# A change to a kernel

A Trainium2 kernel in raw Bass. Each change is traced through the code before it is run; then its result is given, and at the end why.

## The inputs

From the reference program:

~~~python
kernel_name = 'mk_macaron_d1_jaxref_r8_f81ab6'
~~~

The reference program's inputs, by name, type and shape:

~~~text
L0_attn_x: float32 [2, 1024, 128]
L0_attn_ln_g: float32 [2, 128]
L0_attn_ln_b: float32 [2, 128]
L0_attn_W_in: float32 [2, 256, 128]
L0_attn_b_in: float32 [2, 256]
L0_attn_W_h: float32 [2, 128, 128]
L0_attn_b_h: float32 [2, 128]
L0_attn_W_out: float32 [2, 128, 128]
L0_attn_b_out: float32 [2, 128]
L0_ffn_gate_w: float32 [8, 128]
L0_ffn_expert_gate: float32 [8, 352, 128]
L0_ffn_expert_up: float32 [8, 352, 128]
L0_ffn_expert_down: float32 [8, 128, 352]
L0_ffn_shared_gate: float32 [352, 128]
L0_ffn_shared_up: float32 [352, 128]
L0_ffn_shared_down: float32 [128, 352]
~~~

## The kernel

This version passes the check below. Parts that the changes do not touch are left out, as marked.

~~~python
from contextlib import ExitStack
import concourse.bass as bass
from concourse import mybir
F32 = mybir.dt.float32
F16 = mybir.dt.float16
U32 = mybir.dt.uint32
ALU = mybir.AluOpType
ACT = mybir.ActivationFunctionType
AX = mybir.AxisListType
P = 128
STEPS = 64
SEQS = 2
TOK = STEPS * SEQS
LAYERS = 2
EXPERTS = 8
FFNS = 1 + EXPERTS
START = 15
LAG = STEPS + 12
RING = 2 * STEPS
HALVES = 2 * STEPS
LEAD_HI, LEAD_LO = 3, 1
FIRST_SLOT = -10
BEHIND = 3
ROOM = 5.2
TAKEN = {8: 2, 10: 2.5, 11: 2, 15: 1.6, 21: 2, 23: 2.5, 24: 2, 27: 1.6, 36: 2, 39: 1.2, 43: 2, 46: 1.2}
DVE_BUSY = (13, 15, 25, 27, 39, 51)
EPS = 1e-5
GUARD = 1e-20
X_SCALE = 16.0
W_SCALE = 64.0
UNSCALE = 1.0 / (X_SCALE * W_SCALE)
H_SCALE = 16384.0
H_GRID = H_SCALE / 2048
ROUND = 1.5 * 2 ** 23 * H_GRID
SLOTS = 12
STATE = SEQS * SLOTS
COPIES = 4
C_STEP = 7
HI, LO = 5, 11
GATE, GATE_STEP, INVERSE = 3, 8, 8
FACTORS = (0.0, -1.0 / H_SCALE, H_SCALE / 2, 0.0, 1.0, 1.0, -1.0, 2.0 / H_SCALE, 0.0, -H_SCALE, -0.5, 0.0)
Z_SCALE = H_SCALE * W_SCALE
GATE_FLOOR = -1.0 + 2.0 ** -24
PIECES = 8
AT_IN1 = dict(stats_x=1, moments_x=2, y=10, gate0=26, gate1=27,
              inverse0=28, inverse1=36, inverse2=44, inverse3=45, inverse4=58, inverse5=62,
              inverse6=66, inverse7=69,
              rstd_x=3, rstd_y=4, biased=12, saved=40,
              turned=17, project_v=21, project_b=21, project_u=23, normed=14, affine=18, gate_tanh=24)
# ... lines 50 to 53 left out
AT_JOIN = dict(read_out=55, x=55)
AT_FFN = dict(
# ... lines 56 to 58 left out
           turned=87, logits=93, high=88, full=89, logits_copied=96),
    b=dict(stats=56, moments=57, normed=70, low=79, top_logit=83, total=93, inv_total=94,
           top_probs=98, top_index=100, inv_pair=107,
           rstd=58, exps=84, probs=95, pair=99, mix=108,
           turned=73, logits=79, high=74, full=75, logits_copied=82))
IN1 = dict(
    dve=["stats_x", "moments_x", "y", "gate0", "gate1", *(f"inverse{n}" for n in range(PIECES))],
    pool=["eps_x", "rstd_x", "var_y", "eps_y", "rstd_y", "biased", "saved"],
    pe=["turned", "projected"],
    act=["normed", "affine", "gate_tanh"])
IN2 = dict(
    dve=["y", "stats_y", "moments_y", "normed", "gate0", "inverse0", "gate1",
         *(f"inverse{n}" for n in range(1, PIECES))],
    pool=["biased", "eps_y", "rstd_y"],
    pe=["read_out", "turned", "projected"],
    act=["affine", "gate_tanh"])
JOIN = dict(dve=["x"], pool=[], pe=["read_out"], act=[])
FFN_IN = dict(
    dve=["stats", "moments", "normed", "top_logit", "total", "inv_total", "top_probs",
         "top_index", "inv_pair"],
    pool=["eps", "rstd", "shifted", "exps", "probs", "pair", "guarded", "weights", "index_f",
          "first", "second", "mix"],
    pe=["turned", "logits"],
    act=["high", "full", "logits_copied"])
class Window:
    def __init__(self, n):
        self.static = n
    def parity(self, d):
        return (self.static + d) % 2
    def tile(self, d):
        return self.static + d
    def active(self, d, tiles):
        return 0 <= self.static + d < tiles
    def count(self, per, d, c, layer=0):
        return max(per * (self.static + d) + c, 0)
class Stage:
    def __init__(self, steps, sems):
        self.steps, self.sem = steps, sems
    def past(self, win, eng, step, d):
        steps = self.steps[eng]
        return win.count(len(steps), d, steps.index(step) + 1)
def macaron(nc, x, ln_g, ln_b, w_in, b_in, b_vh, b_h_row, w_h, w_out, b_out, gate_w, expert_gate,
            expert_up, expert_down, shared_gate, shared_up, shared_down, out):
    T = x.shape[1]
    TILES = T // STEPS
    F = shared_down.shape[0]
    CHUNKS = -(-F // P)
    CH = [min(P, F - c * P) for c in range(CHUNKS)]
    JOBS = FFNS * CHUNKS
    FIRST, LAST = -2, TILES + 2
    with ExitStack() as ctx:
        def sb(name, shape, dt=F32):
            return ctx.enter_context(nc.sbuf_tensor(name, shape, dt))
        def sem(name):
            return ctx.enter_context(nc.semaphore(name))
# ... lines 114 to 136 left out
        x0 = [sb(f"x0_{q}", [TOK, P]) for q in range(2)]
        acc_a = [sb(f"acc_a{q}", [TOK, P]) for q in range(2)]
        x1 = [sb(f"x1_{q}", [TOK, P]) for q in range(2)]
        x2 = [sb(f"x2_{q}", [TOK, P]) for q in range(2)]
# ... lines 141 to 148 left out
        y1 = sb("y1", [TOK, P])
        hist = sb("hist", [P, (RING - LAG + 2 * (RING + RING - LAG) + STEPS) * STATE], F16)
        coef = [[sb(f"coef{l}{q}", [P, TOK, SLOTS]) for q in range(2)] for l in range(LAYERS)]
# ... lines 152 to 154 left out
        u_tanh = [sb(f"u_tanh{l}", [P, TOK]) for l in range(LAYERS)]
        xn = [sb(f"xn{l}", [TOK, P]) for l in range(LAYERS)]
        xaT = [sb(f"xaT{l}", [P, TOK]) for l in range(LAYERS)]
        st = {s: sb(f"st_{s}", [TOK, 6]) for s in ("x", "y0", "y1", "fa", "fb")}
        mv = {s: sb(f"mv_{s}", [TOK, 2]) for s in ("x", "y0", "y1", "fa", "fb")}
        ve = {s: sb(f"ve_{s}", [TOK, 1]) for s in ("x", "y0", "y1", "fa", "fb")}
        rs = {s: sb(f"rs_{s}", [TOK, 1]) for s in ("x", "y0", "y1", "fa", "fb")}
        fn = {h: sb(f"fn_{h}", [TOK, P]) for h in "ab"}
        fT = {h: sb(f"fT_{h}", [P, TOK]) for h in "ab"}
        rt = {h: {n: sb(f"rt_{n}_{h}", [TOK, w], U32 if n == "index" else F32)
                  for n, w in dict(logits=8, top=8, shifted=8, exps=8, total=1, inv=1, probs=8,
                                   ptop=8, index=8, pair=1, guarded=1, ipair=1, weights=2,
                                   index_f=2, first=8, second=8).items()} for h in "ab"}
        zb = [[ctx.enter_context(nc.psum_tensor(f"zb{l}{q}", [P, 512], F32)) for q in range(2)]
              for l in range(LAYERS)]
        gu = [ctx.enter_context(nc.psum_tensor(f"gu{q}", [P, 2, 2 * TOK], F32)) for q in range(2)]
        dn = [ctx.enter_context(nc.psum_tensor(f"dn{q}", [P, 512], F32)) for q in range(2)]
        w_loaded = sem("w_loaded")
        gw_loaded = sem("gw_loaded")
        G_PARTS = [(0, 1)] + [(e, min(e + 2, FFNS)) for e in range(1, FFNS, 2)]
        D_PARTS = [(0, 1)] + [(e, min(e + 4, FFNS)) for e in range(1, FFNS, 4)]
# ... lines 176 to 182 left out
        POOL_CONSTS = 5 + 2 + SLOTS + 6 + 4 + BEHIND + 2
        DVE_CONSTS = 13
# ... lines 185 to 196 left out
        def stage(name, steps):
            return Stage(steps, {e: sem(f"{name}_{e}") for e, s in steps.items() if s})
        in1, in2, join = stage("in1", IN1), stage("in2", IN2), stage("join", JOIN)
        ffn_in = {h: stage(f"ffn_in_{h}", FFN_IN) for h in "ab"}
        block = ctx.enter_context(nc.Block())
        def windows(run, first=FIRST):
            for n in range(first, LAST + 1):
                run(Window(n))
        def rnn_slot(win, k):
            g = win.static * STEPS + k // 2 - START
            return g if k % 2 == 0 and 0 <= g < T + LAG else None
        def layer_step(g, l):
            n = g - l * LAG
            return divmod(n, STEPS) if 0 <= n < T else None
        def h_count(g, l):
            return min(max(g - l * LAG, 0), T)
# ... lines 213 to 244 left out
        def jobs_at(win, k, at):
            for w in range(2):
                if halves(win, w):
                    for j in range(JOBS):
                        if at[j] == k - w * HALVES:
                            yield j, w, halves(win, w)
        def products_at(win, k):
            for w in range(2):
                if halves(win, w) and k % 2 == 0:
                    for j in range(JOBS):
                        passes = [p for p in range(6) if 2 * product_slots[j][p] == k - w * HALVES]
                        for g in range(2):
                            if [p for p in passes if p // 3 == g]:
                                yield j, w, halves(win, w), g, [p % 3 for p in passes if p // 3 == g]
        def splits_at(win, k, lead):
            if win.static in (-2, -1):
                for e in range(FFNS):
                    if begin[max(e * CHUNKS - lead, 0)] == k + (win.static + 1) * HALVES:
                        yield e
        def wide(win, w, e):
            n = win.static + w
            return 0 <= n <= TILES or n == TILES + 1 and e < FFNS // 2 + 1
        def halves(win, w):
            return [(h, d) for h, d in (("a", w + 1), ("b", w - 3)) if win.active(d, TILES)]
        def span(on):
            return slice(0 if on[0][0] == "a" else TOK, 2 * TOK if on[-1][0] == "b" else TOK)
        def at_step(buf, t):
            return buf[:, SEQS * t:SEQS * (t + 1), :].rearrange("p s c -> p (s c)")
        def place(g, l):
            return (l * RING + (g - l * LAG) % RING) * STATE
        def states(g, on, slot):
            at = place(g, on[0])
            step = place(g, 1) - at if len(on) > 1 else STATE
            return hist[:, at:at + len(on) * step].rearrange("p (l x) -> p l x", l=len(on))[:, :, slot:STATE:SLOTS]\
                .unsqueeze(3).to_broadcast([P, len(on), SEQS, COPIES])
        cols = {"a": slice(0, TOK), "b": slice(TOK, 2 * TOK)}
        rows = [slice(e * F + c * P, e * F + c * P + CH[c]) for e in range(FFNS) for c in range(CHUNKS)]
        @block.sync
        def _(sp):
            def window(win):
                d = 2
                if win.active(d, TILES):
                    sp.wait_ge(acc_done["a"], win.count(FFNS, 0, 1))
                    sp.wait_ge(ffn_in["a"].sem["dve"], ffn_in["a"].past(win, "dve", "normed", d - 1))
                    for s in range(SEQS):
                        t = win.tile(d)
                        src = x[s, bass.ds(t * STEPS, STEPS), :]
                        sp.dma_start(x0[win.parity(d)][s:TOK:SEQS, :], src)\
                          .then_inc(x_loaded, 16)
                d = -3
                if win.active(d, TILES):
                    sp.wait_ge(acc_done["b"], win.count(FFNS, d, FFNS))
                    sp.wait_ge(out_stored, win.count(32, d, 0))
                    for s in range(SEQS):
                        t = win.tile(d)
                        dst = out[s, bass.ds(t * STEPS, STEPS), :]
                        sp.dma_start(dst, acc_b[win.parity(d)][s:TOK:SEQS, :])\
                          .then_inc(out_stored, 16)
            window(Window(FIRST))
            sp.dma_start(gw[:], gate_w).then_inc(gw_loaded, 16)
            wd_v = wd[:].rearrange("p (e c) d -> p e c d", c=CHUNKS)
            def load_gate_up(n):
                a, b = G_PARTS[n]
                for g, shared, routed in ((0, shared_gate, expert_gate), (1, shared_up, expert_up)):
                    src = shared if n == 0 else routed[:, (a - 1) * F:(b - 1) * F]
                    sp.dma_start(w32[g][:, a * F:b * F], src).then_inc(g_loaded[n], 16)
# ... lines 311 to 341 left out
        def _(pool):
# ... lines 343 to 351 left out
            def recurrent_consts():
                for l in range(LAYERS):
                    pool.memset(hist[:, place(l * LAG - 1, l):place(l * LAG - 1, l) + STATE], 0.0).then_inc(consts_pool, 1)
                for slot, value in enumerate(FACTORS):
                    pool.memset(factors[:, slot:slot + 1], value).then_inc(consts_pool, 1)
                for q in range(2):
                    pool.memset(feed[q][:], 0.0).then_inc(consts_pool, 1)
                pool.wait_ge(consts_pool, 5 + 2 + SLOTS + 2)
                for q in range(2):
                    for slot, value in ((4, ROUND), (5, -ROUND)):
                        pool.memset(feed[q][:, :, :, slot], value).then_inc(consts_pool, 1)
            def gate_consts(n):
                l, q = divmod(n, 2)
                pool.tensor_copy(coef[l][q][:], factors[:].unsqueeze(1).to_broadcast([P, TOK, SLOTS]))\
                    .then_inc(consts_pool, 1)
            def token_consts():
                for q in range(BEHIND):
                    pool.memset(hidden[q][:, cols["b"]], 0.0).then_inc(consts_pool, 1)
                for q in range(2):
                    pool.memset(xs[q][:, :, cols["b"]], 0.0).then_inc(consts_pool, 1)
            def rstd(win, stg, name, d, moments, suffix=""):
                pool.wait_ge(stg.sem["dve"], stg.past(win, "dve", moments, d))
                pool.tensor_scalar(ve[name][:], mv[name][:, 1:2], EPS, None, ALU.add).then_inc(stg.sem["pool"], 1)
                pool.wait_ge(stg.sem["pool"], stg.past(win, "pool", "eps" + suffix, d))
                pool.tensor_tensor(rs[name][:], ve[name][:], minus_half[:], ALU.pow).then_inc(stg.sem["pool"], 1)
            def route(win, h, k, d, q):
                stg, r, at = ffn_in[h], rt[h], AT_FFN[h]
                if k == at["rstd"]:
                    rstd(win, stg, "f" + h, d, "moments")
                if k == at["exps"]:
                    pool.wait_ge(stg.sem["dve"], stg.past(win, "dve", "top_logit", d))
                    pool.tensor_scalar(r["shifted"][:], r["logits"][:], r["top"][:, 0:1], None,
                                       ALU.subtract).then_inc(stg.sem["pool"], 1)
                    pool.wait_ge(stg.sem["pool"], stg.past(win, "pool", "shifted", d))
                    pool.tensor_tensor(r["exps"][:], euler[:], r["shifted"][:], ALU.pow).then_inc(stg.sem["pool"], 1)
                if k == at["probs"]:
                    pool.wait_ge(stg.sem["dve"], stg.past(win, "dve", "inv_total", d))
                    pool.tensor_scalar(r["probs"][:], r["exps"][:], r["inv"][:], None, ALU.mult).then_inc(stg.sem["pool"], 1)
                if k == at["pair"]:
                    pool.wait_ge(stg.sem["dve"], stg.past(win, "dve", "top_probs", d))
                    pool.tensor_tensor(r["pair"][:], r["ptop"][:, 0:1], r["ptop"][:, 1:2], ALU.add).then_inc(stg.sem["pool"], 1)
                    pool.wait_ge(stg.sem["pool"], stg.past(win, "pool", "pair", d))
                    pool.tensor_scalar(r["guarded"][:], r["pair"][:], GUARD, None, ALU.add).then_inc(stg.sem["pool"], 1)
                if k == at["mix"]:
                    pool.wait_ge(stg.sem["dve"], stg.past(win, "dve", "inv_pair", d))
                    pool.tensor_scalar(r["weights"][:], r["ptop"][:, 0:2], r["ipair"][:], 0.5,
                                       ALU.mult, ALU.mult).then_inc(stg.sem["pool"], 1)
                    pool.tensor_copy(r["index_f"][:], r["index"][:, 0:2]).then_inc(stg.sem["pool"], 1)
                    pool.wait_ge(stg.sem["pool"], stg.past(win, "pool", "index_f", d))
                    for n, name in enumerate(("first", "second")):
                        pool.tensor_scalar(r[name][:], experts[:], r["index_f"][:, n:n + 1],
                                           r["weights"][:, n:n + 1], ALU.is_equal, ALU.mult).then_inc(stg.sem["pool"], 1)
                    pool.wait_ge(stg.sem["pool"], stg.past(win, "pool", "second", d))
                    pool.tensor_tensor(comb[h][q][:], r["first"][:], r["second"][:], ALU.add).then_inc(stg.sem["pool"], 1)
            def in_1(win, k, d):
                at = AT_IN1
                if k == at["rstd_x"]:
                    rstd(win, in1, "x", d, "moments_x", "_x")
                if k == at["rstd_y"]:
                    pool.wait_ge(in1.sem["pool"], in1.past(win, "pool", "rstd_x", d))
                    pool.tensor_scalar(mv["y0"][:, 1:2], mv["x"][:, 1:2], rs["x"][:, 0:1], rs["x"][:, 0:1],
                                       ALU.mult, ALU.mult).then_inc(in1.sem["pool"], 1)
                    pool.wait_ge(in1.sem["pool"], in1.past(win, "pool", "var_y", d))
                    pool.tensor_scalar(ve["y0"][:], mv["y0"][:, 1:2], EPS, None, ALU.add).then_inc(in1.sem["pool"], 1)
                    pool.wait_ge(in1.sem["pool"], in1.past(win, "pool", "eps_y", d))
                    pool.tensor_tensor(rs["y0"][:], ve["y0"][:], minus_half[:], ALU.pow).then_inc(in1.sem["pool"], 1)
                if k == at["biased"]:
                    pool.wait_ge(in1.sem["dve"], in1.past(win, "dve", "y", d))
                    pool.tensor_tensor(y0b[win.parity(d)][:], y0[:], bo[:, 0, :], ALU.add).then_inc(in1.sem["pool"], 1)
                if k == at["saved"]:
                    pool.wait_ge(in2.sem["pool"], in2.past(win, "pool", "biased", d - 2))
                    pool.tensor_tensor(x1[win.parity(d)][:], acc_a[win.parity(d)][:], bo[:, 1, :], ALU.add)\
                        .then_inc(in1.sem["pool"], 1)
            def in_2(win, k, d):
                at = AT_IN2
                if k == at["biased"]:
                    pool.wait_ge(in2.sem["dve"], in2.past(win, "dve", "y", d))
                    pool.wait_ge(in1.sem["pool"], in1.past(win, "pool", "saved", d))
                    pool.wait_ge(join.sem["dve"], join.past(win, "dve", "x", d - 2))
                    pool.tensor_tensor(y1b[win.parity(d)][:], y1[:], x1[win.parity(d)][:], ALU.add).then_inc(in2.sem["pool"], 1)
                if k == at["rstd_y"]:
                    rstd(win, in2, "y1", d, "moments_y", "_y")
            def window(win):
                for k in range(HALVES):
                    if win.static == -1:
                        if k == 0:
                            pool.wait_ge(w_loaded, 16 * 12)
                            recurrent_consts()
                        if k in (24, 40, 56, 72):
                            gate_consts((24, 40, 56, 72).index(k))
                        if k == 88:
                            token_consts()
                    if win.active(0, TILES):
                        in_1(win, k, 0)
                    if win.active(-1, TILES):
                        in_2(win, k, -1)
                    for h, d in (("b", -2), ("a", 2)):
                        if win.active(d, TILES):
                            route(win, h, k, d, win.parity(1))
            windows(window)
        @block.scalar
        def _(act):
            def split_high(e):
                for n, (a, b) in enumerate(G_PARTS):
                    if e == a:
                        act.wait_ge(g_loaded[n], 32)
                for g in range(2):
                    act.activation(w_hi[g][:, e * F:(e + 1) * F], w32[g][:, e * F:(e + 1) * F],
                                   ACT.Copy, scale=W_SCALE).then_inc(hi_made, 1)
            def recurrent_high():
                act.wait_ge(w_loaded, 16 * 12)
                act.activation(wh16[0][:], wh[:], ACT.Copy, scale=W_SCALE).then_inc(rnn_hi, 1)
                act.activation(wo16[0][:], wo[:], ACT.Copy, scale=W_SCALE).then_inc(rnn_hi, 1)
            def drive_in(win, stg, at, l, k, d):
                q = win.parity(d)
                if l == 0 and k == at["normed"]:
                    act.wait_ge(stg.sem["dve"], stg.past(win, "dve", "y", d))
                    act.wait_ge(stg.sem["pool"], stg.past(win, "pool", "rstd_y", d))
                    act.activation(xn[0][:], y0[:], ACT.Copy, scale=rs["y0"][:, 0:1]).then_inc(stg.sem["act"], 1)
                if k == at["affine"]:
                    act.wait_ge(stg.sem["pe"], stg.past(win, "pe", "turned", d))
                    act.activation(xaT[l][:], zb[l][q][:, 3 * TOK:4 * TOK], ACT.Identity,
                                       scale=lng[:, l:l + 1], bias=lnb[:, l:l + 1]).then_inc(stg.sem["act"], 1)
                if k == at["gate_tanh"]:
                    act.wait_ge(stg.sem["pe"], stg.past(win, "pe", "projected", d))
                    act.activation(u_tanh[l][:], zb[l][q][:, TOK:2 * TOK], ACT.Tanh, scale=0.5,
                                       bias=half_bu[:, l:l + 1]).then_inc(stg.sem["act"], 1)
            def ffn_input(win, h, k, d, bank):
                stg, at = ffn_in[h], AT_FFN[h]
                if k == at["high"]:
                    act.wait_ge(stg.sem["pe"], stg.past(win, "pe", "turned", d))
                    act.activation(xs[win.parity(1)][:, 0, cols[h]], bank[:, 3 * TOK:4 * TOK],
                                       ACT.Copy, scale=X_SCALE).then_inc(stg.sem["act"], 1)
                if k == at["full"]:
                    act.activation(fT[h][:], bank[:, 3 * TOK:4 * TOK], ACT.Copy).then_inc(stg.sem["act"], 1)
                if k == at["logits_copied"]:
                    act.wait_ge(stg.sem["pe"], stg.past(win, "pe", "logits", d))
                    act.activation(rt[h]["logits"][:], bank[:, 2 * TOK:2 * TOK + EXPERTS],
                                       ACT.Copy).then_inc(stg.sem["act"], 1)
            def window(win):
                if win.static == 0:
                    act.wait_ge(consts_dve, DVE_CONSTS)
                for k in range(HALVES):
                    for e in splits_at(win, k, LEAD_HI):
                        split_high(e)
                    if win.static == -1 and k == HALVES - 20:
                        recurrent_high()
                    g = rnn_slot(win, k)
                    for l in range(LAYERS):
                        if g is not None and layer_step(g, l):
                            d, t = layer_step(g, l)
                            act.wait_ge(z_ready[l], h_count(g, l) + 1)
                            z = zb[l][d % 2][:, SEQS * t:SEQS * (t + 1)]
                            c_slots = feed[g % 2][:, l, :, 1:C_STEP + 2:C_STEP]
                            act.activation(c_slots,
                                           z.unsqueeze(2).to_broadcast([P, SEQS, 2]), ACT.Tanh,
                                           scale=1.0 / Z_SCALE).then_inc(c_ready[l], 1)
                    for j, w, on in jobs_at(win, k, silu_at):
                        n, c = CH[j % CHUNKS], span(on)
                        act.wait_ge(gu_ready, win.count(JOBS, w + 1, j + 1))
                        act.activation(silu[win.parity(w + j)][0:n, c], gu[win.parity(w + j)][0:n, 0, c], ACT.Silu,
                                       scale=UNSCALE).then_inc(silu_ready, 1)
                    if win.active(0, TILES):
                        drive_in(win, in1, AT_IN1, 0, k, 0)
                    if win.active(-1, TILES):
                        drive_in(win, in2, AT_IN2, 1, k, -1)
                    if win.active(-2, TILES):
                        ffn_input(win, "b", k, -2, zb[1][win.parity(-2)])
                    if win.active(2, TILES):
                        ffn_input(win, "a", k, 2, zb[0][win.parity(1)])
            windows(window)
        @block.vector
        def _(dve):
            dve.memset(ones[:], Z_SCALE / W_SCALE).then_inc(consts_dve, 1)
            def biases():
# ... lines 527 to 540 left out
                for n in (1, 2):
                    dve.wait_ge(consts_dve, 7 + n)
                    dve.scalar_tensor_tensor(out=bias_rows[n][:], in0=bias_part[n][:], scalar=ident[:, n:n + 1],
                                             in1=bias_rows[n - 1][:], op0=ALU.mult, op1=ALU.add).then_inc(consts_dve, 1)
                dve.tensor_scalar(wi[:, :, P:2 * P], wi[:, :, P:2 * P], Z_SCALE, None, ALU.mult)\
                   .then_inc(consts_dve, 1)
                for n, (whole, half) in enumerate(((wh, wh16), (wo, wo16))):
                    dve.wait_ge(rnn_hi, n + 1)
                    dve.scalar_tensor_tensor(out=half[1][:], in0=whole[:], scalar=W_SCALE, in1=half[0][:],
                                             op0=ALU.mult, op1=ALU.subtract).then_inc(consts_dve, 1)
            def normalise(dst, src, name):
                return dve.tensor_scalar(dst[:], src[:], mv[name][:, 0:1], rs[name][:, 0:1],
                                         ALU.subtract, ALU.mult)
            def gate(win, stg, at, l, k, d):
                q = win.parity(d)
                for n in range(2):
                    if k == at[f"gate{n}"]:
                        part = slice(n * TOK // 2, (n + 1) * TOK // 2)
                        dve.wait_ge(stg.sem["act"], stg.past(win, "act", "gate_tanh", d))
                        dve.tensor_scalar(coef[l][q][:, part, GATE::GATE_STEP],
                                          u_tanh[l][:, part].unsqueeze(2).to_broadcast([P, TOK // 2, 2]),
                                          GATE_FLOOR, 1.0, ALU.max, ALU.add).then_inc(stg.sem["dve"], 1)
                for n in range(PIECES):
                    if k == at[f"inverse{n}"]:
                        part = slice(n * TOK // PIECES, (n + 1) * TOK // PIECES)
                        dve.wait_ge(stg.sem["dve"], stg.past(win, "dve", f"gate{2 * n // PIECES}", d))
                        dve.reciprocal(coef[l][q][:, part, INVERSE], coef[l][q][:, part, GATE]).then_inc(stg.sem["dve"], 1)
            def in_1(win, k, d):
                at = AT_IN1
                if k == at["stats_x"]:
                    dve.wait_ge(acc_done["a"], win.count(FFNS, d, FFNS))
                    dve.bn_stats(st["x"][:], acc_a[win.parity(d)][:]).then_inc(in1.sem["dve"], 1)
                if k == at["moments_x"]:
                    dve.wait_ge(in1.sem["dve"], in1.past(win, "dve", "stats_x", d))
                    dve.bn_aggr(mv["x"][:], st["x"][:]).then_inc(in1.sem["dve"], 1)
                if k == at["y"]:
                    dve.wait_ge(in1.sem["pool"], in1.past(win, "pool", "rstd_x", d))
                    normalise(y0, acc_a[win.parity(d)], "x").then_inc(in1.sem["dve"], 1)
                gate(win, in1, at, 0, k, d)
            def in_2(win, k, d):
                at = AT_IN2
                if k == at["y"]:
                    dve.wait_ge(in2.sem["pe"], in2.past(win, "pe", "read_out", d))
                    dve.wait_ge(in1.sem["pool"], in1.past(win, "pool", "biased", d))
                    dve.scalar_tensor_tensor(out=y1[:], in0=zb[1][win.parity(d)][:, 2 * TOK:3 * TOK],
                                             scalar=1.0 / Z_SCALE, in1=y0b[win.parity(d)][:],
                                             op0=ALU.mult, op1=ALU.add).then_inc(in2.sem["dve"], 1)
                if k == at["stats_y"]:
                    dve.wait_ge(in2.sem["dve"], in2.past(win, "dve", "y", d))
                    dve.bn_stats(st["y1"][:], y1[:]).then_inc(in2.sem["dve"], 1)
                if k == at["moments_y"]:
                    dve.wait_ge(in2.sem["dve"], in2.past(win, "dve", "stats_y", d))
                    dve.bn_aggr(mv["y1"][:], st["y1"][:]).then_inc(in2.sem["dve"], 1)
                if k == at["normed"]:
                    dve.wait_ge(in2.sem["pool"], in2.past(win, "pool", "rstd_y", d))
                    normalise(xn[1], y1, "y1").then_inc(in2.sem["dve"], 1)
                gate(win, in2, at, 1, k, d)
            def join_x(win, k, d):
                if k == AT_JOIN["x"]:
                    dve.wait_ge(join.sem["pe"], join.past(win, "pe", "read_out", d))
                    dve.wait_ge(in2.sem["pool"], in2.past(win, "pool", "biased", d))
                    dve.scalar_tensor_tensor(out=x2[win.parity(d)][:], in0=zb[1][win.parity(d)][:, 2 * TOK:3 * TOK],
                                             scalar=1.0 / Z_SCALE, in1=y1b[win.parity(d)][:],
                                             op0=ALU.mult, op1=ALU.add).then_inc(join.sem["dve"], 1)
            def ffn_input(win, h, k, d):
                stg, r, name, at = ffn_in[h], rt[h], "f" + h, AT_FFN[h]
                src = (x0 if h == "a" else x2)[win.parity(d)]
                if k == at["stats"]:
                    if h == "a":
                        dve.wait_ge(x_loaded, win.count(32, d, 32))
                    else:
                        dve.wait_ge(join.sem["dve"], join.past(win, "dve", "x", d))
                    dve.bn_stats(st[name][:], src[:]).then_inc(stg.sem["dve"], 1)
                if k == at["moments"]:
                    dve.wait_ge(stg.sem["dve"], stg.past(win, "dve", "stats", d))
                    dve.bn_aggr(mv[name][:], st[name][:]).then_inc(stg.sem["dve"], 1)
                if k == at["normed"]:
                    dve.wait_ge(stg.sem["pool"], stg.past(win, "pool", "rstd", d))
                    normalise(fn[h], src, name).then_inc(stg.sem["dve"], 1)
                if k == at["low"]:
                    dve.wait_ge(stg.sem["act"], stg.past(win, "act", "full", d))
                    dve.scalar_tensor_tensor(
                        out=xs[win.parity(1)][:, 1, cols[h]], in0=fT[h][:], scalar=X_SCALE,
                        in1=xs[win.parity(1)][:, 0, cols[h]], op0=ALU.mult, op1=ALU.subtract).then_inc(xs_low[h], 1)
                if k == at["top_logit"]:
                    dve.wait_ge(stg.sem["act"], stg.past(win, "act", "logits_copied", d))
                    dve.max(r["top"][:], r["logits"][:]).then_inc(stg.sem["dve"], 1)
                if k == at["total"]:
                    dve.wait_ge(stg.sem["pool"], stg.past(win, "pool", "exps", d))
                    dve.tensor_reduce(r["total"][:], r["exps"][:], AX.X, ALU.add).then_inc(stg.sem["dve"], 1)
                if k == at["inv_total"]:
                    dve.wait_ge(stg.sem["dve"], stg.past(win, "dve", "total", d))
                    dve.reciprocal(r["inv"][:], r["total"][:]).then_inc(stg.sem["dve"], 1)
                if k == at["top_probs"]:
                    dve.wait_ge(stg.sem["pool"], stg.past(win, "pool", "probs", d))
                    dve.max(r["ptop"][:], r["probs"][:]).then_inc(stg.sem["dve"], 1)
                if k == at["top_index"]:
                    dve.wait_ge(stg.sem["dve"], stg.past(win, "dve", "top_probs", d))
                    dve.max_index(r["index"][:], r["ptop"][:], r["probs"][:]).then_inc(stg.sem["dve"], 1)
                if k == at["inv_pair"]:
                    dve.wait_ge(stg.sem["pool"], stg.past(win, "pool", "guarded", d))
                    dve.reciprocal(r["ipair"][:], r["guarded"][:]).then_inc(stg.sem["dve"], 1)
            def split_low(e):
                for g in range(2):
                    dve.wait_ge(hi_made, 2 * e + g + 1)
                    part = slice(e * F, (e + 1) * F)
                    dve.scalar_tensor_tensor(out=w_lo[g][:, part], in0=w32[g][:, part],
                                             scalar=W_SCALE, in1=w_hi[g][:, part], op0=ALU.mult,
                                             op1=ALU.subtract).then_inc(lo_made, 1)
            def multiply(win, h, w, j):
                n, c = CH[j % CHUNKS], cols[h]
                if h == halves(win, w)[0][0]:
                    dve.wait_ge(silu_ready, win.count(JOBS, w + 1, j + 1))
                dve.scalar_tensor_tensor(out=hidden[j % BEHIND][0:n, c], in0=gu[win.parity(w + j)][0:n, 1, c],
                                         scalar=UNSCALE, in1=silu[win.parity(w + j)][0:n, c], op0=ALU.mult,
                                         op1=ALU.mult).then_inc(hid_ready[h], 1)
            def gather(win, h, w, d, e):
# ... lines 658 to 669 left out
                dve.scalar_tensor_tensor(out=acc[:], in0=dn[win.parity(w + e)][:, cols[h]], scalar=weight,
                                         in1=so_far[:], op0=ALU.mult, op1=ALU.add).then_inc(acc_done[h], 1)
            def window(win):
                for k in range(HALVES):
                    for e in splits_at(win, k, LEAD_LO):
                        split_low(e)
                    if win.static == -1 and k == HALVES - 20:
                        biases()
                    g = rnn_slot(win, k)
                    for l in range(LAYERS):
                        if g is not None and layer_step(g, l):
                            d, t = layer_step(g, l)
                            stg = (in1, in2)[l]
                            dve.wait_ge(c_ready[l], h_count(g, l) + 1)
                            if t == 0:
                                dve.wait_ge(stg.sem["dve"], stg.past(Window(d), "dve", "gate0", 0))
                            if t % (STEPS // PIECES) == 0:
                                piece = f"inverse{t // (STEPS // PIECES)}"
                                dve.wait_ge(stg.sem["dve"], stg.past(Window(d), "dve", piece, 0))
                            if g and l == 0 or g >= T:
                                dve.wait_ge(fed, g)
                            dve.tensor_tensor_scan(
                                out=hist[:, place(g, l):place(g, l) + STATE],
                                data0=at_step(coef[l][d % 2], t),
                                data1=feed[g % 2][:, l].rearrange("p s c -> p (s c)"),
                                initial=0.0, op0=ALU.mult, op1=ALU.add).then_inc(h_ready[l], 1)
                    for h in "ab":
                        for j, w, on in jobs_at(win, k, gather_at[h]):
                            for hh, d in on:
                                if hh == h:
                                    gather(win, h, w, d, j // CHUNKS)
                    for h in "ab":
                        for j, w, on in jobs_at(win, k, multiply_at[h]):
                            for hh, d in on:
                                if hh == h:
                                    multiply(win, h, w, j)
                    if win.active(0, TILES):
                        in_1(win, k, 0)
                    if win.active(-1, TILES):
                        in_2(win, k, -1)
                    if win.active(-2, TILES):
                        join_x(win, k, -2)
                        ffn_input(win, "b", k, -2)
                    if win.active(2, TILES):
                        ffn_input(win, "a", k, 2)
                    if g is not None:
                        on = [l for l in range(LAYERS) if layer_step(g + 1, l)]
                        for l in on:
                            if layer_step(g, l):
                                dve.wait_ge(h_ready[l], h_count(g, l) + 1)
                        if on:
                            h_slots = feed[(g + 1) % 2][:, on[0]:on[-1] + 1, :, 0:SLOTS:SLOTS // COPIES]
                            dve.tensor_tensor(h_slots, states(g, on, HI), states(g, on, LO), ALU.add)\
                               .then_inc(fed, 1)
            windows(window)
        @block.tensor
        def _(pe):
            pe.wait_ge(consts_pool, 5)
            def project(win, stg, at, l, k, d):
                bank = zb[l][win.parity(d)]
                if k == at["turned"]:
                    if l == 0 and win.active(d + 1, TILES):
                        pe.wait_ge(ffn_in["a"].sem["act"], ffn_in["a"].past(win, "act", "logits_copied", d + 1))
                    by = "act" if l == 0 else "dve"
                    pe.wait_ge(stg.sem[by], stg.past(win, by, "normed", d))
                    pe.transpose(bank[:, 3 * TOK:4 * TOK], xn[l][:], ident[:]).then_inc(stg.sem["pe"], 1)
                if k == at["project_v"]:
                    pe.wait_ge(stg.sem["act"], stg.past(win, "act", "affine", d))
                    pe.matmul(bank[:, 0:TOK], wi[:, l, P:2 * P], xaT[l][:], start=True, stop=False,
                              skip_group_check=True)
                if k == at["project_b"]:
# ... lines 741 to 745 left out
            def read_out(win, stg, at, l, k, d):
                if k == at["read_out"]:
                    q = win.parity(d)
                    if l == 0:
                        pe.wait_ge(ffn_in["b"].sem["act"], ffn_in["b"].past(win, "act", "logits_copied", d - 2))
                    pe.wait_ge(h_ready[l], win.count(STEPS, d, STEPS, l))
                    first = place(win.tile(d) * STEPS + l * LAG, l)
                    for n, (slot, w) in enumerate(((HI, 0), (HI, 1), (LO, 0))):
                        mm = pe.matmul(zb[1][q][:, 2 * TOK:3 * TOK], hist[:, first + slot:first + STEPS * STATE:SLOTS],
                                       wo16[w][:, l, :], start=(n == 0), stop=(n == 2), skip_group_check=True)
                    mm.then_inc(stg.sem["pe"], 1)
            def ffn_input(win, h, k, d, bank):
                stg, at = ffn_in[h], AT_FFN[h]
                if k == at["turned"]:
                    pe.wait_ge(stg.sem["dve"], stg.past(win, "dve", "normed", d))
                    pe.transpose(bank[:, 3 * TOK:4 * TOK], fn[h][:], ident[:]).then_inc(stg.sem["pe"], 1)
                if k == at["logits"]:
                    pe.wait_ge(stg.sem["act"], stg.past(win, "act", "full", d))
                    if win.static == FIRST:
                        pe.wait_ge(gw_loaded, 16)
                    pe.matmul(bank[:, 2 * TOK:2 * TOK + EXPERTS], fT[h][:], gw[:], start=True,
                                  stop=True, skip_group_check=True).then_inc(stg.sem["pe"], 1)
            def last_of(win, w, early):
                pairs = (("a", w + 1), ("b", w - 3))
                return [(h, d) for h, d in pairs
                        if win.active(d, TILES) or (early and win.static + d == TILES)]
# ... lines 772 to 815 left out
            def window(win):
                for k in range(HALVES):
                    if win.static == -1 and k == HALVES - 20:
                        pe.wait_ge(w_loaded, 16 * 12)
                        pe.wait_ge(consts_dve, DVE_CONSTS)
                        pe.wait_ge(consts_pool, POOL_CONSTS)
                    g = rnn_slot(win, k)
                    for l in range(LAYERS):
                        if g is not None and layer_step(g, l):
                            d, t = layer_step(g, l)
                            if t == 0:
                                stg = (in1, in2)[l]
                                pe.wait_ge(stg.sem["act"], stg.past(Window(d), "act", "gate_tanh", 0))
                            if g - l * LAG:
                                pe.wait_ge(h_ready[l], h_count(g, l))
                            z = zb[l][d % 2][:, SEQS * t:SEQS * (t + 1)]
                            for n, (slot, w) in enumerate(((HI, 0), (HI, 1), (LO, 0))):
                                mm = pe.matmul(z, wh16[w][:, l, :], hist[:, place(g - 1, l) + slot:place(g - 1, l) + STATE:SLOTS],
                                               start=False, stop=(n == 2), skip_group_check=True)
                            mm.then_inc(z_ready[l], 1)
                    for j, w, on, branch, passes in products_at(win, k):
                        gate_or_up(win, on, w, j, branch, passes)
                    for h in "ab":
                        for j, w, on in jobs_at(win, k, down_at[h]):
                            down(win, on, w, j, h)
                    if win.active(0, TILES):
                        project(win, in1, AT_IN1, 0, k, 0)
                    if win.active(-1, TILES):
                        read_out(win, in2, AT_IN2, 0, k, -1)
                        project(win, in2, AT_IN2, 1, k, -1)
                    if win.active(-2, TILES):
                        read_out(win, join, AT_JOIN, 1, k, -2)
                        ffn_input(win, "b", k, -2, zb[1][win.parity(-2)])
                    if win.active(2, TILES):
                        ffn_input(win, "a", k, 2, zb[0][win.parity(1)])
            windows(window)
def kernel(**inputs):
# ... lines 853 to 857 left out
    D = b_in.shape[1] // 2
    def turned(w):
        return w.transpose(2, 0, 1).reshape(w.shape[2], -1)
# ... lines 861 to 874 left out
    for name, v in arrays.items():
        maps[name] = np.ascontiguousarray(v)
        args.append(nc.dram_tensor(name, v.shape, mybir.dt.from_np(v.dtype), kind="ExternalInput").ap())
    args.append(nc.dram_tensor("out", a["L0_attn_x"].shape, F32, kind="ExternalOutput").ap())
# ... lines 879 to 882 left out
~~~

## The check

Each version is built for the chip and then run in the instruction-level simulator with its race detector on. The run must end, and the outputs must be finite and agree with the reference within bounds. A version can fail by a data race, a semaphore race, a deadlock, NaN or inf, wrong values, a read of memory that it has not written, or a refusal by the build. The simulator fills memory that was never written with NaN and refuses most reads of bytes that still belong to an earlier tile. The race detector takes semaphore waits and drains, with what follows from them, as order. Queue order serves between TensorE's matmuls and transposes, except in the row-tile case below; on another engine it does not order a compute instruction's write after an earlier compute instruction's read, whatever the distance. It also counts as data races, when nothing orders them, two engines on one PSUM bank and 32-partition quadrant, reads included; two matmuls from different row tiles of one tiling mode into one bank and quadrant; and two Pool instructions in which different Q7 cores both read or both write the same 16 partitions, the cores being counted from each operand's start partition. A wait on an engine's compute instruction covers its earlier compute instructions. Most reads of SBUF or PSUM bytes last written under another tensor's name are refused, padding included.

## Change 1, to the kernel above

~~~diff
--- before.py
+++ after.py
@@ -40,7 +40,7 @@
 GATE, GATE_STEP, INVERSE = 3, 8, 8
 FACTORS = (0.0, -1.0 / H_SCALE, H_SCALE / 2, 0.0, 1.0, 1.0, -1.0, 2.0 / H_SCALE, 0.0, -H_SCALE, -0.5, 0.0)
 Z_SCALE = H_SCALE * W_SCALE
-GATE_FLOOR = -1.0 + 2.0 ** -24
+GATE_GUARD = 1.0 - 2.0 ** -23
 PIECES = 8
 AT_IN1 = dict(stats_x=1, moments_x=2, y=10, gate0=26, gate1=27,
               inverse0=28, inverse1=36, inverse2=44, inverse3=45, inverse4=58, inverse5=62,
@@ -62,24 +62,23 @@
            rstd=58, exps=84, probs=95, pair=99, mix=108,
            turned=73, logits=79, high=74, full=75, logits_copied=82))
 IN1 = dict(
-    dve=["stats_x", "moments_x", "y", "gate0", "gate1", *(f"inverse{n}" for n in range(PIECES))],
+    dve=["stats_x", "moments_x", "y", *(f"inverse{n}" for n in range(PIECES))],
     pool=["eps_x", "rstd_x", "var_y", "eps_y", "rstd_y", "biased", "saved"],
     pe=["turned", "projected"],
-    act=["normed", "affine", "gate_tanh"])
+    act=["normed", "affine", "gate_tanh", "gate0", "gate1"])
 IN2 = dict(
-    dve=["y", "stats_y", "moments_y", "normed", "gate0", "inverse0", "gate1",
-         *(f"inverse{n}" for n in range(1, PIECES))],
-    pool=["biased", "eps_y", "rstd_y"],
+    dve=["y", "stats_y", "moments_y", *(f"inverse{n}" for n in range(PIECES))],
+    pool=["biased", "eps_y", "rstd_y", "shift"],
     pe=["read_out", "turned", "projected"],
-    act=["affine", "gate_tanh"])
+    act=["normed", "affine", "gate_tanh", "gate0", "gate1"])
 JOIN = dict(dve=["x"], pool=[], pe=["read_out"], act=[])
 FFN_IN = dict(
-    dve=["stats", "moments", "normed", "top_logit", "total", "inv_total", "top_probs",
+    dve=["stats", "moments", "top_logit", "total", "inv_total", "top_probs",
          "top_index", "inv_pair"],
-    pool=["eps", "rstd", "shifted", "exps", "probs", "pair", "guarded", "weights", "index_f",
+    pool=["eps", "rstd", "shift", "shifted", "exps", "probs", "pair", "guarded", "weights", "index_f",
           "first", "second", "mix"],
     pe=["turned", "logits"],
-    act=["high", "full", "logits_copied"])
+    act=["normed", "high", "full", "logits_copied"])
 class Window:
     def __init__(self, n):
         self.static = n
@@ -159,6 +158,7 @@
         mv = {s: sb(f"mv_{s}", [TOK, 2]) for s in ("x", "y0", "y1", "fa", "fb")}
         ve = {s: sb(f"ve_{s}", [TOK, 1]) for s in ("x", "y0", "y1", "fa", "fb")}
         rs = {s: sb(f"rs_{s}", [TOK, 1]) for s in ("x", "y0", "y1", "fa", "fb")}
+        sh = {s: sb(f"sh_{s}", [TOK, 1]) for s in ("y1", "fa", "fb")}
         fn = {h: sb(f"fn_{h}", [TOK, P]) for h in "ab"}
         fT = {h: sb(f"fT_{h}", [P, TOK]) for h in "ab"}
         rt = {h: {n: sb(f"rt_{n}_{h}", [TOK, w], U32 if n == "index" else F32)
@@ -285,7 +285,7 @@
                 d = 2
                 if win.active(d, TILES):
                     sp.wait_ge(acc_done["a"], win.count(FFNS, 0, 1))
-                    sp.wait_ge(ffn_in["a"].sem["dve"], ffn_in["a"].past(win, "dve", "normed", d - 1))
+                    sp.wait_ge(ffn_in["a"].sem["act"], ffn_in["a"].past(win, "act", "normed", d - 1))
                     for s in range(SEQS):
                         t = win.tile(d)
                         src = x[s, bass.ds(t * STEPS, STEPS), :]
@@ -374,10 +374,15 @@
                 pool.tensor_scalar(ve[name][:], mv[name][:, 1:2], EPS, None, ALU.add).then_inc(stg.sem["pool"], 1)
                 pool.wait_ge(stg.sem["pool"], stg.past(win, "pool", "eps" + suffix, d))
                 pool.tensor_tensor(rs[name][:], ve[name][:], minus_half[:], ALU.pow).then_inc(stg.sem["pool"], 1)
+            def shift(win, stg, name, d, suffix=""):
+                pool.wait_ge(stg.sem["pool"], stg.past(win, "pool", "rstd" + suffix, d))
+                pool.tensor_scalar(sh[name][:], mv[name][:, 0:1], rs[name][:, 0:1], -1.0, ALU.mult, ALU.mult)\
+                    .then_inc(stg.sem["pool"], 1)
             def route(win, h, k, d, q):
                 stg, r, at = ffn_in[h], rt[h], AT_FFN[h]
                 if k == at["rstd"]:
                     rstd(win, stg, "f" + h, d, "moments")
+                    shift(win, stg, "f" + h, d)
                 if k == at["exps"]:
                     pool.wait_ge(stg.sem["dve"], stg.past(win, "dve", "top_logit", d))
                     pool.tensor_scalar(r["shifted"][:], r["logits"][:], r["top"][:, 0:1], None,
@@ -431,6 +436,7 @@
                     pool.tensor_tensor(y1b[win.parity(d)][:], y1[:], x1[win.parity(d)][:], ALU.add).then_inc(in2.sem["pool"], 1)
                 if k == at["rstd_y"]:
                     rstd(win, in2, "y1", d, "moments_y", "_y")
+                    shift(win, in2, "y1", d, "_y")
             def window(win):
                 for k in range(HALVES):
                     if win.static == -1:
@@ -468,6 +474,10 @@
                     act.wait_ge(stg.sem["dve"], stg.past(win, "dve", "y", d))
                     act.wait_ge(stg.sem["pool"], stg.past(win, "pool", "rstd_y", d))
                     act.activation(xn[0][:], y0[:], ACT.Copy, scale=rs["y0"][:, 0:1]).then_inc(stg.sem["act"], 1)
+                if l == 1 and k == at["normed"]:
+                    act.wait_ge(stg.sem["pool"], stg.past(win, "pool", "shift", d))
+                    act.activation(xn[1][:], y1[:], ACT.Identity, scale=rs["y1"][:, 0:1], bias=sh["y1"][:, 0:1])\
+                       .then_inc(stg.sem["act"], 1)
                 if k == at["affine"]:
                     act.wait_ge(stg.sem["pe"], stg.past(win, "pe", "turned", d))
                     act.activation(xaT[l][:], zb[l][q][:, 3 * TOK:4 * TOK], ACT.Identity,
@@ -476,8 +486,19 @@
                     act.wait_ge(stg.sem["pe"], stg.past(win, "pe", "projected", d))
                     act.activation(u_tanh[l][:], zb[l][q][:, TOK:2 * TOK], ACT.Tanh, scale=0.5,
                                        bias=half_bu[:, l:l + 1]).then_inc(stg.sem["act"], 1)
+                for n in range(2):
+                    if k == at[f"gate{n}"]:
+                        part = slice(n * TOK // 2, (n + 1) * TOK // 2)
+                        act.activation(coef[l][q][:, part, GATE::GATE_STEP],
+                                       u_tanh[l][:, part].unsqueeze(2).to_broadcast([P, TOK // 2, 2]),
+                                       ACT.Copy, scale=GATE_GUARD, bias=1.0).then_inc(stg.sem["act"], 1)
             def ffn_input(win, h, k, d, bank):
                 stg, at = ffn_in[h], AT_FFN[h]
+                if k == at["normed"]:
+                    src = (x0 if h == "a" else x2)[win.parity(d)]
+                    act.wait_ge(stg.sem["pool"], stg.past(win, "pool", "shift", d))
+                    act.activation(fn[h][:], src[:], ACT.Identity, scale=rs["f" + h][:, 0:1], bias=sh["f" + h][:, 0:1])\
+                       .then_inc(stg.sem["act"], 1)
                 if k == at["high"]:
                     act.wait_ge(stg.sem["pe"], stg.past(win, "pe", "turned", d))
                     act.activation(xs[win.parity(1)][:, 0, cols[h]], bank[:, 3 * TOK:4 * TOK],
@@ -553,17 +574,10 @@
                                          ALU.subtract, ALU.mult)
             def gate(win, stg, at, l, k, d):
                 q = win.parity(d)
-                for n in range(2):
-                    if k == at[f"gate{n}"]:
-                        part = slice(n * TOK // 2, (n + 1) * TOK // 2)
-                        dve.wait_ge(stg.sem["act"], stg.past(win, "act", "gate_tanh", d))
-                        dve.tensor_scalar(coef[l][q][:, part, GATE::GATE_STEP],
-                                          u_tanh[l][:, part].unsqueeze(2).to_broadcast([P, TOK // 2, 2]),
-                                          GATE_FLOOR, 1.0, ALU.max, ALU.add).then_inc(stg.sem["dve"], 1)
                 for n in range(PIECES):
                     if k == at[f"inverse{n}"]:
                         part = slice(n * TOK // PIECES, (n + 1) * TOK // PIECES)
-                        dve.wait_ge(stg.sem["dve"], stg.past(win, "dve", f"gate{2 * n // PIECES}", d))
+                        dve.wait_ge(stg.sem["act"], stg.past(win, "act", f"gate{2 * n // PIECES}", d))
                         dve.reciprocal(coef[l][q][:, part, INVERSE], coef[l][q][:, part, GATE]).then_inc(stg.sem["dve"], 1)
             def in_1(win, k, d):
                 at = AT_IN1
@@ -591,9 +605,6 @@
                 if k == at["moments_y"]:
                     dve.wait_ge(in2.sem["dve"], in2.past(win, "dve", "stats_y", d))
                     dve.bn_aggr(mv["y1"][:], st["y1"][:]).then_inc(in2.sem["dve"], 1)
-                if k == at["normed"]:
-                    dve.wait_ge(in2.sem["pool"], in2.past(win, "pool", "rstd_y", d))
-                    normalise(xn[1], y1, "y1").then_inc(in2.sem["dve"], 1)
                 gate(win, in2, at, 1, k, d)
             def join_x(win, k, d):
                 if k == AT_JOIN["x"]:
@@ -614,9 +625,6 @@
                 if k == at["moments"]:
                     dve.wait_ge(stg.sem["dve"], stg.past(win, "dve", "stats", d))
                     dve.bn_aggr(mv[name][:], st[name][:]).then_inc(stg.sem["dve"], 1)
-                if k == at["normed"]:
-                    dve.wait_ge(stg.sem["pool"], stg.past(win, "pool", "rstd", d))
-                    normalise(fn[h], src, name).then_inc(stg.sem["dve"], 1)
                 if k == at["low"]:
                     dve.wait_ge(stg.sem["act"], stg.past(win, "act", "full", d))
                     dve.scalar_tensor_tensor(
@@ -682,7 +690,7 @@
                             stg = (in1, in2)[l]
                             dve.wait_ge(c_ready[l], h_count(g, l) + 1)
                             if t == 0:
-                                dve.wait_ge(stg.sem["dve"], stg.past(Window(d), "dve", "gate0", 0))
+                                dve.wait_ge(stg.sem["act"], stg.past(Window(d), "act", "gate0", 0))
                             if t % (STEPS // PIECES) == 0:
                                 piece = f"inverse{t // (STEPS // PIECES)}"
                                 dve.wait_ge(stg.sem["dve"], stg.past(Window(d), "dve", piece, 0))
@@ -730,8 +738,7 @@
                 if k == at["turned"]:
                     if l == 0 and win.active(d + 1, TILES):
                         pe.wait_ge(ffn_in["a"].sem["act"], ffn_in["a"].past(win, "act", "logits_copied", d + 1))
-                    by = "act" if l == 0 else "dve"
-                    pe.wait_ge(stg.sem[by], stg.past(win, by, "normed", d))
+                    pe.wait_ge(stg.sem["act"], stg.past(win, "act", "normed", d))
                     pe.transpose(bank[:, 3 * TOK:4 * TOK], xn[l][:], ident[:]).then_inc(stg.sem["pe"], 1)
                 if k == at["project_v"]:
                     pe.wait_ge(stg.sem["act"], stg.past(win, "act", "affine", d))
@@ -757,7 +764,7 @@
             def ffn_input(win, h, k, d, bank):
                 stg, at = ffn_in[h], AT_FFN[h]
                 if k == at["turned"]:
-                    pe.wait_ge(stg.sem["dve"], stg.past(win, "dve", "normed", d))
+                    pe.wait_ge(stg.sem["act"], stg.past(win, "act", "normed", d))
                     pe.transpose(bank[:, 3 * TOK:4 * TOK], fn[h][:], ident[:]).then_inc(stg.sem["pe"], 1)
                 if k == at["logits"]:
                     pe.wait_ge(stg.sem["act"], stg.past(win, "act", "full", d))
~~~

### Trace

1. Hunks in the diff's order.
- `GATE_FLOOR` becomes `GATE_GUARD = 1.0 - 2.0 ** -23`.
- `IN1`, `IN2` and `FFN_IN` are re-listed: `gate0`, `gate1` and the second-layer and FFN `normed` move from `dve` to `act`, and `shift` joins `pool`. Semaphore counts follow these lists.
- New SBUF `sh` [TOK, 1] for `y1`, `fa`, `fb`.
- SP's wait before reloading `x0` moves to the act semaphore.
- Pool gains `shift`, called after `rstd` in `route` and `in_2`.
- ScalarE gains `normed` for `xn[1]` and `fn[h]`, and the gate writes into `coef`.
- VectorE loses the gate writes and two `normed` blocks; `inverse` and the scan at t = 0 wait on act `gate`.
- PE's two `turned` waits move to act `normed`.

2. Counts. `past` is per·(n+d)+index+1, with per being the list length. In1 act is now normed 1, affine 2, gate_tanh 3, gate0 4, gate1 5, matching issue keys 14, 18, 24, 26, 27. In1 dve has 11 entries: keys 1, 2, 10, then 28, 36, 44, 45, 58, 62, 66, 69. For FFN "b" act the keys are normed 70, high 74, full 75, logits_copied 82. Pool "b" runs eps, rstd and shift together at 58, before shifted at 84. The counts agree wherever keys are printed; some `AT_IN2` and "a" keys are left out.

3. Value of the gate. `ACT.Copy, scale=GATE_GUARD, bias=1.0` on tanh = -1 gives 2^-23, which is positive, so the reciprocal stays finite. At tanh = 1 it gives 2 - 2^-23, a relative error near 6e-8. The normalisation uses bias -mean·rstd, which is the same algebra. The immediate scale and bias on `ACT.Copy` and the [P, 1] scale and bias on `ACT.Identity` are both legal on ScalarE.

4. `sh` before its first read: is it written? `pool.wait_ge(..."rstd" + suffix...)` precedes the write of `sh[name]`, and ScalarE waits on pool `shift` before `normed`. The wait also covers `rs`, and through pool's wait on `moments` it covers the source tile. This chain is closed by `stg.past(win, "pool", "shift", d)`.

5. Could ScalarE's `coef` write collide with Pool's `gate_consts`? In window -1 PE executes `pe.wait_ge(consts_pool, POOL_CONSTS)` at k = 108. ScalarE's `gate_tanh` in window 0 waits for PE `projected`, issued later. So the constants are ordered before `gate0`.

6. Could it collide with scans of tile d-2, which used the same `coef[l][q]`? In layer 0, tile d-2's last scan falls at k = 28 of window d-1. PE's next step takes `pe.wait_ge(h_ready[l], h_count(g, l))`, and ScalarE waits on `z_ready[l]` for it before window d. Layer 1 follows the same loop one lag later: `LAG` is 76 steps, and tile d-1's steps separate the two uses of a buffer. The reciprocals of tile d-2 are older on VectorE and are covered too.

7. Now the new neighbours on ScalarE. `gate_tanh` at k = 24 runs `act.activation(u_tanh[l][:], ...).then_inc(stg.sem["act"], 1)`. At k = 26 the new code runs `act.activation(coef[l][q][:, part, GATE::GATE_STEP], u_tanh[l][:, part]...)`. The loop `for n in range(2): if k == at[f"gate{n}"]:` contains no wait. The removed VectorE block had `dve.wait_ge(stg.sem["act"], stg.past(win, "act", "gate_tanh", d))`, and that wait went with it. Does anything else order this read after the `u_tanh` write?

8. Window 0, layer 0, tile 0. ScalarE waits for PE `projected`, writes `u_tanh[0]` and raises the in1 act semaphore to 3. At k = 26, `rnn_slot` gives g = 0 + 13 - 15 = -2, hence None: no `z_ready` wait is taken. `drive_in` then reaches `gate0`, which reads `u_tanh[0][:, 0:64]`. No wait on count 3 stands between them in ScalarE's stream. PE's own wait for `gate_tanh` comes at t = 0, which is g = 0, k = 30, after both gates at 26 and 27.

9. Middle window, n = 5, k = 26. Here ScalarE first takes `act.wait_ge(z_ready[0], h_count(g, 0) + 1)` with g = 318. PE made that z after `h_ready` of g = 317, whose scan waited on `c_ready` of g = 317. ScalarE issued that activation at k = 24 before `drive_in`, so it precedes `gate_tanh`. The wait therefore proves nothing about `gate_tanh`. Layer 1's recurrent wait at the same k has the same shape.

10. Could a silu wait at k = 25 or 26 carry the order? `gu_ready` would have to depend on a ScalarE increment made by `gate_tanh` or issued after it. Through a silu, that would need one at k = 25, then its multiply, then a product that waited on it, all before k = 26's silu. The job schedule and `gate_or_up` are left out, but any such product uses a later buffer and cannot hold in every window. PE's printed waits before k = 30 reach only act `affine`, which precedes `gate_tanh`.

11. Does ScalarE's queue order count? The check takes semaphore waits and drains as order and, between compute instructions of one engine, grants queue order only between TensorE's matmuls and transposes, except in the row-tile case. The Trainium skill's PSUM page calls the ScalarE queue strict FIFO, but that is issue order. Its VectorE page reports that a same-engine read-after-write without a semaphore was read stale on silicon, and names a ScalarE accumulator output used by the next operation as such a case. Other printed code waits on its own engine's semaphore in that position: pool's `eps` before `pow`, VectorE's `stats` before `bn_aggr`. So `gate0` reads `u_tanh` unordered after its write, and `gate1` at k = 27 does the same.

12. Remaining places.
- `fn[h]` rewrite: ScalarE passed `high`, which waits on PE `turned` of the earlier tile. Closed.
- `x0` reload: SP waits on act `normed` of the earlier tile, which is the true last normalising reader. Closed by the moved line.
- `u_tanh` rewrite in the next window: VectorE's `inverse4` waits on `gate1`, its scans feed `h_ready`, and ScalarE's `z_ready` waits follow. Closed.
- Deadlock: `gate0` at k = 26 waits on nothing, so `inverse0` at 28 and the scan at k = 30 can proceed. No cycle is seen.
- Three [TOK, 1] tiles add little space.

13. Weighing: counts, operands, initialisation and numbers hold. The one fault is the missing wait between `gate_tanh` and the gate reads on ScalarE, present from window 0 for layer 0 whatever the schedule of unseen lines is likely to be. The forecast is a data race on `u_tanh`; the remaining doubt is whether the detector treats a read after a write on one ScalarE queue as ordered.

Verdict before the run: it fails with a data race (chance of passing: 13 in 100).

### Result

The version failed with a data race.

~~~text
RaceCondition: Single-core race (core 0)
READ(u_tanh0) without proper synchronization with prior op WRITE(u_tanh0) which is Activation instruction #67, but this READ is only synchronized with Activation instructions through #65.
Prior Instruction I-1526 : ACT Activation wait:S[in1_pe]>=2 out=[dt.float32@u_tanh0_set:[[128, 128], [1, 128]]] in=[dt.float32@zb00_set+128:[[512, 128], [1, 128]], dt.float32@half_bu_set:[[2, 128], [1, 1]], 0.5, 0] func=ActivationFunctionType.Tanh  update:S[in1_act]++1
Current Instruction I-1527 : ACT Activation out=[dt.float32@coef00_set+3:[[1536, 128], [12, 64], [8, 2]]] in=[dt.float32@u_tanh0_set:[[128, 128], [1, 64], [0, 2]], 1, 0.9999998807907104, 0] func=ActivationFunctionType.Copy  update:S[in1_act]++1
~~~

## Trying a fix

Steps 7 and 8 found this fault: I-1526 is `gate_tanh` writing `u_tanh0`, I-1527 is `gate0` reading it, synchronized only through #65, not #67. Each gate activation needs the lost wait on `gate_tanh`, placed in the shared loop so that both halves and layers have it.

~~~diff
--- before.py
+++ after.py
@@ -490,4 +490,5 @@
                     if k == at[f"gate{n}"]:
                         part = slice(n * TOK // 2, (n + 1) * TOK // 2)
+                        act.wait_ge(stg.sem["act"], stg.past(win, "act", "gate_tanh", d))
                         act.activation(coef[l][q][:, part, GATE::GATE_STEP],
                                        u_tanh[l][:, part].unsqueeze(2).to_broadcast([P, TOK // 2, 2]),
~~~

The wait asks for the count that `gate_tanh` itself raises, 3 in window 0 of layer 0, so the tanh is complete before either half is read. It adds no increment, and that activation is issued earlier on ScalarE, so no cycle is expected. The reuse of `y1`, `x2`, `sh` and `coef` follows from later waits. What remains is a second fault near left-out keys, or a numerical surprise in the biased Copy, hidden by this early stop. Chance of passing: 85 in 100.

The patched version passed the check.

The run confirms that the wait between the tanh and the gate reads is enough, in the code that both layers share, though the message names only layer 0; it tested one patch and was not made on a chip. The patch cures the fault and gives up none of the change. "Each gate activation needs the lost wait" is too strong: in layer 0 `gate1` at k = 27 is covered by the wait before `gate0` at k = 26. For layer 1 the order rests on left-out `AT_IN2` keys.

## Why change 1 failed

The check takes waits and drains as order, and between compute instructions of one engine queue order serves only between TensorE's matmuls and transposes, except in the row-tile case. In the passing kernel the gates were on VectorE, and the cross-engine wait on `gate_tanh` in their block ordered this read.

Harm on a chip is unclear. The VectorE page measured stale same-engine reads, one from a ScalarE accumulator output, but none where a plain activation output is the next activation's stream input; `gate0` also starts at column 0, far from the write's tail.

The trace in hindsight. The forecast of the change was right. Step 7 decided it by noticing the wait that left with the VectorE block; steps 8 and 11 tied it to window 0 and to the rule.

Step 10 is false in "reach only act `affine`": at k = 17 PE's `turned` also waits on act `normed` and on `logits_copied`, both issued before `gate_tanh`. In middle windows PE's `h_ready` wait at k = 28 even reaches the recurrent Tanh that ScalarE issues at k = 26, after `gate_tanh`, but it comes later than both gates, so the finding stands. The same step guesses at the left-out job schedule and `gate_or_up`; the message settles window 0 for layer 0 and says nothing of the other windows.

Step 12's "normed of the earlier tile, which is the true last normalising reader" is false: SP waits on d - 1 = 1, the other parity; the reader of the reloaded buffer is the tile at d = 0, covered as an earlier instruction.

The result settles step 13's doubt about one ScalarE queue. The pass of the patched version bears out its view that counts and numbers hold within the check's bounds.

To carry over. When a consumer is moved onto its producer's engine, check that the semaphore wait moves with it: under this check ScalarE's queue order does not order a read after the write it needs.
